# A change to a kernel

A Trainium2 kernel in raw Bass. Each change is traced through the code before it is run; then its result is given, and at the end why.

## The inputs

From the reference program:

~~~python
kernel_name = 'mk_flamingo_gated_d2_seqx_r8_b06e83'
~~~

The reference program's inputs, by name, type and shape:

~~~text
x: float32 [8, 256, 128]
ctx_1024: float32 [8, 512, 128]
g_xattn: float32 [2]
g_ffn: float32 [2]
L0_xattn_Wq: float32 [128, 128]
L0_xattn_bq: float32 [128]
L0_xattn_Wk: float32 [128, 128]
L0_xattn_bk: float32 [128]
L0_xattn_Wv: float32 [128, 128]
L0_xattn_bv: float32 [128]
L0_xattn_Wo: float32 [128, 128]
L0_xattn_bo: float32 [128]
L0_ffn_gate_w: float32 [8, 128]
L0_ffn_gate_b: float32 [8]
L0_ffn_w1: float32 [8, 512, 128]
L0_ffn_b1: float32 [8, 512]
L0_ffn_w2: float32 [8, 128, 512]
L0_ffn_b2: float32 [8, 128]
L1_xattn_sa_wq: float32 [128, 128]
L1_xattn_sa_bq: float32 [128]
L1_xattn_sa_wk: float32 [128, 128]
L1_xattn_sa_bk: float32 [128]
L1_xattn_sa_wv: float32 [128, 128]
L1_xattn_sa_bv: float32 [128]
L1_xattn_ln1_g: float32 [128]
L1_xattn_ln1_b: float32 [128]
L1_xattn_ca_wq: float32 [128, 128]
L1_xattn_ca_bq: float32 [128]
L1_xattn_ca_wk: float32 [128, 128]
L1_xattn_ca_bk: float32 [128]
L1_xattn_ca_wv: float32 [128, 128]
L1_xattn_ca_bv: float32 [128]
L1_xattn_ln2_g: float32 [128]
L1_xattn_ln2_b: float32 [128]
L1_xattn_fc1_w: float32 [128, 512]
L1_xattn_fc1_b: float32 [512]
L1_xattn_fc2_w: float32 [512, 128]
L1_xattn_fc2_b: float32 [128]
L1_xattn_ln3_g: float32 [128]
L1_xattn_ln3_b: float32 [128]
L1_ffn_g1: float32 [128]
L1_ffn_g2: float32 [128]
L1_ffn_wq: float32 [128, 128]
L1_ffn_wk: float32 [128, 32]
L1_ffn_wv: float32 [128, 32]
L1_ffn_wo: float32 [128, 128]
L1_ffn_gate: float32 [128, 4]
L1_ffn_w1: float32 [4, 128, 384]
L1_ffn_w2: float32 [4, 384, 128]
L1_ffn_w3: float32 [4, 128, 384]
~~~

## The kernel

This version passes the check below. Parts that the changes do not touch are left out, as marked.

~~~python
from contextlib import ExitStack
import numpy as np
import concourse.bass as bass
import concourse.mybir as mybir
from concourse.alu_op_type import AluOpType as ALU
F32 = mybir.dt.float32
BF16 = mybir.dt.bfloat16
ACT = mybir.ActivationFunctionType
AX = mybir.AxisListType
P = 128
D = 128
B = 8
SQ = 256
QT = SQ // P
SC = 512
HEADS = 16
HD = D // HEADS
PARTS = 3
ROWS = PARTS * PARTS * HD
MROW = ROWS
KROWS = MROW + PARTS
GH = 4
NG = HEADS // GH
VW = 32
SCALE = float(HD) ** -0.5
RING = 9
TWO_ONES = float(np.array(0x3F803F80, np.uint32).view(np.float32))
BIG = -1.0e30
E0, H0 = 8, 512
HALF = B // 2
GT = HALF * QT
TILE = 256
NT = HALF * SQ // TILE + E0 - 1
WRING = 4
WCOLS = 2 * H0 + H0 // P + D
E1, H1 = 4, 384
T1 = H1 // P
HF = 512
BLK = 512
NBLK = B * SQ // BLK
BT = BLK // P
EPS = 1e-5
EPS_RMS = 1.1920928955078125e-07
class Att:
    def __init__(self, name, keys, own_kv, rope, wo, tail):
        self.name, self.keys, self.own_kv, self.rope, self.wo, self.tail = name, keys, own_kv, rope, wo, tail
        self.kt = keys // P
        self.slots = HEADS * self.kt * SQ // 1024
        self.hps = HEADS // self.slots
        self.gs = self.slots // NG
        self.lead = 2 * self.gs + 1
        self.avs = self.kt // 2
    def units(self, s):
        return 1 if self.rope and s % self.gs else 2
ATTS = [
    Att("att0", SC, False, False, True, "gate"),
# ... lines 57 to 60 left out
N = len(ATTS) * B
RUNS = [(0, N)]
def att(n):
    return ATTS[n // B]
def run_of(n):
    return next((lo, hi) for lo, hi in RUNS if lo <= n < hi)
MISC_KINDS = ("xT", "q", "k", "v", "maxT", "ctx", "aT", "proj", "nT", "f.back", "f.nT", "m0.gate", "m0.rank",
              "m0.xT", "m0.down", "m1.gate", "m1.down")
E_KINDS = ("E", "m0.h", "f.h", "m1.h")
def post_items(n):
    a = att(n)
    if n < B and n % HALF == HALF - 1:
        return {4: [("ctx", n, 0)], 5: [("ctx", n, 1)], 6: [("aT", n, None)], 7: [("proj", n, None)],
                9: [("apply", n, None)], 10: [("nT", n, None)]}
    it = {6: [("ctx", n, 0)], 7: [("ctx", n, 1)], 15: [("nT", n, None)]}
    if a.wo:
        it[8] = [("aT", n, None)]
        it[10 if a.rope else 11] = [("proj", n, None)]
        it[12 if a.rope else 14] = [("apply", n, None)]
    else:
        it[8] = [("resid", n, None)]
        it[10] = [("center", n, None)]
        it[13] = [("apply", n, None)]
    return it
def s_units(n, s, u):
    out = [("S", n, (s, u))]
    a = att(n)
    gs = a.gs
    if u == a.units(s) - 1 and s % gs == gs - 1:
        out.append(("maxsplit", n, s // gs))
    return out
def s_plan(lo, hi):
    plan = {(n, s): [] for n in range(lo, hi) for s in range(att(n).slots)}
    plan[None] = []
    for n in range(lo, hi):
        a = att(n)
        for t in range(a.slots):
            at = t - a.lead
            if at >= 0:
                plan[(n, at)].append((n, t))
            elif n == lo:
                plan[None].append((n, t))
            else:
                p = att(n - 1)
# ... lines 105 to 108 left out
                else:
                    at = p.slots + at
                plan[(n - 1, at)].append((n, t))
    return plan
def ffn_items():
    it = {}
    def put(n, p, *steps):
        it.setdefault((n, p), []).extend(steps)
    for i in range(NBLK):
        n = 2 * B + 2 * i + 3
        put(n, 2, ("f.load", i, None))
        put(n, 5, ("f.h", i, 0))
        put(n, 6, ("f.h", i, 1))
        put(n, 12, ("f.down", i, None))
        put(n, 13, ("f.back", i, None))
        put(n, 14, ("f.stat", i, 0))
        put(n, 15, ("f.center", i, None))
        put(n + 1, 0, ("f.scale", i, None))
        put(n + 1, 2, ("f.gate", i, None))
        put(n + 1, 3, ("f.stat", i, 1))
        put(n + 1, 4, ("f.store", i, 0))
        put(n + 1, 5, ("f.again", i, None))
        put(n + 1, 6, ("f.stat", i, 2))
        put(n + 1, 7, ("f.store", i, 1))
        put(n + 1, 8, ("f.rms", i, None))
        put(n + 1, 11, ("f.nT", i, None))
        put(n + 1, 12, ("f.store", i, 2))
    for i in range(NBLK - 1):
        n = 3 * B + 2 * i + 3
        put(n, 3, ("m1.xload", i, None))
        if i < 2:
            put(n, 4, ("m1.load", i, None))
        put(n, 8, ("m1.gate", i, None))
        for k in range(5):
            put(n, 9 + k, ("m1.choose", i, k))
    return it
def moe0_items():
    it = {}
    def put(n, p, *steps):
        it.setdefault((n + p // 16, p % 16), []).extend(steps)
    put(0, 5, ("m0.const", 0, None))
    for k in range(2 * NT):
        put(1, 4 + 2 * k, ("m0.fill", k // NT, k % NT))
    for b in range(B):
        if b % HALF < HALF - 1:
            put(b + 2, 3, ("m0.gate", b, None))
            for k in range(3):
                put(b + 2, 5 + k, ("m0.choose", b, k))
            put(b + 2, 9, ("m0.rank", b, None))
    for g in range(B // HALF):
        last = HALF * g + HALF - 1
        n = last + 1
        put(n, 11, ("m0.gate", last, None))
        for k in range(3):
            put(n, 12, ("m0.choose", last, k))
        put(n, 13, ("m0.rank", last, None))
        for k in range(3):
            put(n, 14 + k, ("m0.plan", g, k))
        put(n, 16, ("m0.wload", g, 0))
        for j in range(GT):
            put(n, 16 + j // 2, ("m0.scatter", g, j))
        for k in range(1, WRING):
            put(n, 20, ("m0.wload", g, k))
        put(n, TILES_AT[g] - 2, ("m0.xload", g, 0), ("m0.xload", g, 1))
        for k in range(NT):
            p = TILES_AT[g] + k
            if k + WRING < NT:
                put(n, p + 3 + g, ("m0.wload", g, k + WRING))
            if k + 2 < NT:
                put(n, p + 1, ("m0.xload", g, k + 2))
        p = TILES_AT[g] + NT + 3
        m = B + HALF * g
        put(n, p, ("loadx", m, None))
        put(n, p + 1, ("loadx", m + 1, None))
        put(n, p + 2, ("xstat", m, None))
        put(n, p + 4, ("xapply", m, None))
        put(n, p + 5, ("xT", m, None), ("xstore", m, None))
        put(n, p + 6, ("q", m, None), ("qsplit", m, None), ("xstat", m + 1, None))
        put(n, p + 7, ("k", m, None), ("ksplit", m, 0))
        put(n, p + 8, ("qstore", m, None))
        put(n, p + 9, ("kstore", m, None))
    return it
def tile_items():
    it = {}
    for g in range(B // HALF):
        n = HALF * g + HALF
        for x in range(NT + 2):
            p = TILES_AT[g] + x
            it[(n + p // 16, p % 16)] = [(kind, g, x - lag) for lag, kind in ((1, "m0.h"), (2, "m0.down"), (0, "m0.xT"))
                                         if 0 <= x - lag < NT]
    return it
def expert_steps(k):
    def place(x):
        return x // (E1 * T1), (x // T1 % E1, x % T1)
    steps = []
    if 1 <= k <= NBLK * E1 * T1:
        steps.append(("m1.mul",) + place(k - 1))
    if k < NBLK * E1 * T1:
        steps.append(("m1.h",) + place(k))
    if k > T1 and k % T1 == 1:
        i, (e, _) = place(k - T1 - 1)
        steps.append(("m1.down", i, e))
        if e == E1 - 1:
            steps.append(("m1.store", i, None))
            if i + 2 < NBLK:
                steps.append(("m1.load", i + 2, None))
    return steps
def sends_near(n):
    return n < 2 * B and n % HALF == HALF - 1 and n > HALF
def sends_beside(n, arg):
    return n <= 2 * B - HALF + 1 and n % HALF == 1 and n > HALF and arg >= 2
def opens_half(n):
    return B <= n < 2 * B and n % HALF == 0
FFN_ITEMS = ffn_items()
TILES_AT = (24, 26)
MOE0_ITEMS = moe0_items()
TILE_ITEMS = tile_items()
QUARTERS = 4
QH = HEADS // QUARTERS
PARTS_AT = (0, 3, 7, 11)
WEIGHTS_AT = B + HALF - 1
def body(n, plan):
    a = att(n)
    lo, hi = run_of(n)
    items = {p: [] for p in range(16)}
    def put(p, *steps):
        items[p] += list(steps)
    put(1, ("maxT", n, 1))
    if n + 1 < hi:
        for hf in range(QUARTERS):
            put((3, 4, 7, 11)[hf] if opens_half(n + 1) else PARTS_AT[hf], ("loadqk", n + 1, hf))
    if n > lo:
        put(2, ("loadres", n - 1, None))
    put(4 if a.rope else 5, ("maxT", n, 2))
    put(8 if a.rope else 9, ("maxT", n, 3))
    if n + 1 < hi:
        put(13, ("maxT", n + 1, 0))
    if n + 2 < hi and not opens_half(n + 2):
        if n + 2 < 2 * B:
            put(0, ("xapply", n + 2, None))
            put(1, ("xT", n + 2, None))
            if n + 2 >= B:
                put(2, ("xstore", n + 2, None))
        long_k = att(n + 2).kt > 2
        put(2, ("q", n + 2, None), ("qsplit", n + 2, None))
        put(4, ("k", n + 2, None), ("ksplit", n + 2, 0))
        put(5, ("qstore", n + 2, None))
        if long_k:
            put(6, ("ksplit", n + 2, 1))
        put(10 if long_k else 9, ("kstore", n + 2, None))
    if n > lo:
        for p, st in post_items(n - 1).items():
            put(p, *st)
    if n + 1 < hi:
        put(12 if a.rope else 10, ("v", n + 1, None))
    if n + 3 < hi:
        if n + 3 < 2 * B and not (n + 3 >= B and (n + 3) % HALF < 2):
            put(8, ("loadx", n + 3, None))
            put(14, ("xstat", n + 3, None))
        if not B <= n + 3 < 2 * B:
            put(12, ("loadin", n + 3, None))
    for k in range(2):
        if 0 <= 2 * (n - WEIGHTS_AT) + k < 2 + 3 * E1:
            put((6, 12)[k], ("weights", n, 2 * (n - WEIGHTS_AT) + k))
    for p in range(16):
        put(p, *MOE0_ITEMS.get((n, p), ()))
        put(p, *FFN_ITEMS.get((n, p), ()))
    out = []
    per = 16 // a.slots
    for s in range(a.slots):
        ahead = [(m, t, u) for m, t in plan[(n, s)] for u in range(att(m).units(t))]
        units = [s_units(*x) for x in ahead]
        product = []
        if s >= a.gs:
            product = [("AV", n, (s // a.gs - 1, x)) for x in range(a.avs) if (x + 1) * a.gs // a.avs - 1 == s % a.gs]
        elif n > lo:
            p = att(n - 1)
# ... lines 286 to 303 left out
def weave(units, chunks):
    rest = chunks[1:]
    if not units:
        units = [[]]
    last, gaps = len(units) - 1, max(1, len(rest) - 1)
    out = list(chunks[0])
    for k, unit in enumerate(units):
        out += unit
        for i, chunk in enumerate(rest):
            if (2 * i * last + gaps) // (2 * gaps) == k:
                out += chunk
    return out
def project(n):
    steps = [("q", n, None), ("qsplit", n, None), ("k", n, None), ("ksplit", n, 0)]
    if att(n).kt > 2:
        steps.append(("ksplit", n, 1))
    return steps
def start_steps(plan):
    out = [("loadx", 0, None), ("loadin", 0, None), ("loadx", 1, None), ("loadin", 1, None)]
    out += [("k", 0, None), ("xstat", 0, None), ("ksplit", 0, 0), ("xapply", 0, None), ("xstat", 1, None)]
    out += [("xT", 0, None), ("q", 0, None), ("qsplit", 0, None), ("ksplit", 0, 1)]
    out += [("kstore", 0, None), ("qstore", 0, None)] + [("loadqk", 0, hf) for hf in range(QUARTERS)] + [("late", 0, None)]
    out += [("xapply", 1, None), ("xT", 1, None), ("v", 0, None)] + project(1) + [("tables", 0, None)]
    out += [("loadx", 2, None)]
    for k, (n, s) in enumerate(plan[None]):
        for u in range(2):
            out += s_units(n, s, u)
        if k == att(0).gs:
            out += [("maxT", 0, 0), ("qstore", 1, None), ("kstore", 1, None), ("loadin", 2, None)]
    return out + [("xstat", 2, None)]
def moe1_steps():
    n, last = N - 1, NBLK - 1
# ... lines 336 to 346 left out
def all_steps():
    out = []
    for lo, hi in RUNS:
        plan = s_plan(lo, hi)
        out += start_steps(plan)
        for n in range(lo, hi):
            out += body(n, plan)
    return out + moe1_steps()
STEPS = all_steps()
def count(kinds, last=lambda st: True):
    at = {}
    for st in STEPS:
        if st[0] in kinds and last(st):
            at[st] = len(at)
    return at
BANKS = 7
# ... lines 363 to 371 left out
        elif st[0] in MISC_KINDS:
# ... lines 373 to 381 left out
BANK = banks()
GROUP = count(("AV", "f.down"), lambda st: st[0] != "AV" or st[2][1] == att(st[1]).avs - 1)
def group(n, g):
    return GROUP[("AV", n, (g, att(n).avs - 1))]
def heads_half(n, h):
    return (("E", n, h // att(n).hps - 1), 1)
def ring_users():
    user = {}
    for st, c in RING_AT.items():
        if st[0] == "E":
            g = st[2] // att(st[1]).gs
            user[c] = ("av", group(st[1], g) + 1)
        elif st[0] == "f.h":
            user[c] = ("av", GROUP[("f.down", st[1], None)] + 1)
        else:
            user[c] = ("bank", ("m1.down", st[1], st[2][0]))
    return user
RING_AT = count(("E", "f.h", "m1.h"))
USER = ring_users()
IN_PER = {"att0": 16, "att1": 0, "att2": 32, "att3": 16}
OUT_PER = {"att0": 16, "att1": 32, "att2": 32, "att3": 32}
def in_count(n):
    return sum(IN_PER[att(m).name] for m in range(n % 2, n + 1, 2))
def out_count(n):
    return sum(OUT_PER[att(m).name] for m in range(n % 2, n + 1, 2))
def program(nc, dram, outs):
    es = ExitStack()
    with es:
        def sb(name, shape, dt=F32):
            return es.enter_context(nc.sbuf_tensor(name, shape, dt))
        def sem(name):
            return es.enter_context(nc.semaphore(name))
        def scratch(name, shape, dt=F32):
            return nc.dram_tensor(name, shape, dt, kind="Internal").ap()
        T = B * SQ
# ... lines 417 to 423 left out
        def k_parts(par, keys):
            flat = k_scr[par][0:PARTS * PARTS * P * keys]
            return flat.rearrange("(t p c) -> t p c", t=PARTS * PARTS, p=P)
        RES = {"att0": ("x", "x1"), "att1": ("z", "y1"), "att2": ("y1", "y2"), "att3": ("z4", "u")}
        NEXT = {"att1": "att2", "att2": "ffn", "att3": "moe1"}
        def batch_rows(name, b):
            return rows[name].rearrange("(b t p) d -> b p t d", p=P, t=QT)[b]
        def block_rows(name, i):
            return rows[name][i * BLK:(i + 1) * BLK, :].rearrange("(t p) d -> p t d", p=P)
        ps = es.enter_context(nc.psum_tensor("ps", [P, BANKS, 512], F32))
        av_ps = es.enter_context(nc.psum_tensor("av_ps", [P, 512], F32))
# ... lines 435 to 437 left out
        WI = {n: i for i, n in enumerate(("att0_q", "att0_k", "att0_v", "att0_o", "att1_q", "att1_k", "att1_v",
# ... lines 439 to 441 left out
        VI = {n: i for i, n in enumerate(("att0_bo", "att0_bv", "att1_bv", "att2_bv", "att1_g", "att1_b",
                                          "att2_g", "att2_b", "ffn_g", "ffn_b", "g1", "att3_g"))}
        cols = sb("cols", [P, 8])
        CI = {n: i for i, n in enumerate(("att0_q", "att0_k", "att1_q", "att1_k", "att2_q", "att2_k", "fc2_b"))}
# ... lines 446 to 448 left out
        GI = {"att0": 0, "ffn": 1, "moe0": 2, "moe1": 3}
# ... lines 450 to 470 left out
        def k_heads(keys):
            return Kst2[:, :, 0:HEADS * keys].rearrange("p a (h c) -> p a h c", h=HEADS)
# ... lines 473 to 475 left out
        OT = sb("OT", [P, 2, NG, SQ])
        xr = sb("xr", [P, 2, QT, D])
        xn = sb("xn", [P, QT, D])
        inT = sb("inT", [P, 2, SQ])
# ... lines 480 to 499 left out
        def norm_set(name, t):
            return {"stats": sb(f"{name}_stats", [P, t, 6]), "mv": sb(f"{name}_mv", [P, t, 2]),
                    "rin": sb(f"{name}_rin", [P, t]), "rstd": sb(f"{name}_rstd", [P, t])}
        LX, LA, LF = norm_set("lx", QT), norm_set("la", QT), norm_set("lf", BT)
        FB = sb("FB", [P, 6, BLK])
        def as_rows(buf):
            return buf.rearrange("p (t d) -> p t d", t=BT)
# ... lines 507 to 599 left out
        FIRST = 16 * 3
        VECS = 16
        LATE = 16 * 7
        W1 = 16 * (2 + 3 * E1)
        Y_EVEN, Y_ODD = (NT + 1) // 2, NT // 2
        def k_stores(n):
            return 16 * (PARTS * (n // 2 + 1) - (0 if n % 2 else PARTS - 1))
        def qk_loads(n):
            return 16 * (2 * (n // 2 + 1) + (0 if n % 2 else PARTS - 1))
        def bank(st):
            return ps[:, BANK[st][0], :]
        def filled(st):
            return bank_filled[BANK[st][0]]
        def drained(st):
            return bank_drained[BANK[st][0]]
        def uses(st):
            return BANK[st][1] + 1
        def wait_filled(eng, st):
            eng.wait_ge(filled(st), uses(st))
        def wait_drained(eng, st):
            eng.wait_ge(drained(st), uses(st))
        def m0_tile(g, k):
            return g * (Y_ODD if k % 2 else Y_EVEN) + k // 2
        def w_uses(g, k):
            return g * len(range(k % WRING, NT, WRING)) + k // WRING
        def f_stat(i, s):
            return 3 * i + s + 1
        block = es.enter_context(nc.Block())
        @block.sync
        def _(sp):
            def first(dst, src):
                sp.dma_start(dst, src).then_inc(first_loaded, 16)
            def late(dst, src):
                sp.dma_start(dst, src).then_inc(late_loaded, 16)
            def step(kind, n, arg):
                if kind in ("late", "loadx", "loadin", "qstore", "kstore", "loadqk", "maxT", "loadres", "nT", "weights", "xstore"):
                    att_step(kind, n, arg)
                elif kind == "m0.const":
                    sp.dma_start(m0c[:, :], dram["m0c"]).then_inc(m0c_loaded, 16)
                elif kind == "m0.fill":
                    sp.dma_start(xs_rows[n][arg * TILE:(arg + 1) * TILE, :], dram["blank"]).then_inc(blank_stored, 16)
                elif kind == "m0.xload":
                    if arg == 0:
                        sp.wait_ge(m0_sent, 16 * GT * (n + 1))
                    if m0_tile(n, arg):
                        prev = (n, arg - 2) if arg >= 2 else (n - 1, NT - 1 if (NT - 1) % 2 == arg else NT - 2)
                        wait_filled(sp, ("m0.xT",) + prev)
                    src = xs_rows[n][arg * TILE:(arg + 1) * TILE, :].rearrange("(t p) d -> p t d", p=P)
                    sp.dma_start(xs_in[:, arg % 2, :, :], src).then_inc(m0_xin[arg % 2], 16)
                elif kind == "m0.down":
                    wait_drained(sp, (kind, n, arg))
                    dst = ys_rows[n][arg * TILE:(arg + 1) * TILE, :].rearrange("(t p) d -> p t d", p=P)
                    sp.dma_start(dst, ys_out[:, arg % 2, :, :]).then_inc(m0_ystored[arg % 2], 16)
                elif kind == "f.load":
                    for m in (2 * B + 2 * n, 2 * B + 2 * n + 1):
                        sp.wait_ge(out_stored[m % 2], out_count(m))
                        sp.wait_ge(x_stored[m % 2], 16 * (B // 2))
                    if n:
                        sp.wait_ge(f_stored, 48 * n)
                    sp.dma_start(f_x, feat["ffn"][:, n * BLK:(n + 1) * BLK]).then_inc(f_loaded, 16)
                    sp.dma_start(f_res, block_rows("y2", n)).then_inc(f_loaded, 16)
                    sp.dma_start(f_res2, block_rows("x2", n)).then_inc(f_loaded, 16)
                elif kind == "f.store":
                    if arg == 0:
                        sp.wait_ge(f_stats, f_stat(n, 1))
                        sp.dma_start(block_rows("x3", n), f_res2).then_inc(f_stored, 16)
                    elif arg == 1:
                        sp.wait_ge(f_stats, f_stat(n, 2))
                        sp.dma_start(block_rows("z4", n), f_res).then_inc(f_stored, 16)
                    else:
                        wait_drained(sp, ("f.nT", n, None))
                        sp.dma_start(feat["att3"][:, n * BLK:(n + 1) * BLK], fT).then_inc(f_stored, 16)
                elif kind == "m1.xload":
                    for m in (3 * B + 2 * n, 3 * B + 2 * n + 1):
                        sp.wait_ge(out_stored[m % 2], out_count(m))
                    if n < 2:
                        sp.wait_ge(f_stored, 48 * NBLK)
                    else:
                        sp.wait_ge(q_split, N)
                        sp.wait_ge(k_split, N)
                    sp.dma_start(m1_x[n], feat["moe1"][:, n * BLK:(n + 1) * BLK]).then_inc(m1_xin[n], 16)
                elif kind == "m1.load":
                    par = n % 2
                    if n < 2:
                        sp.wait_ge(f_stored, 48 * NBLK)
                    else:
                        sp.wait_ge(m1_stored[par], 16 * (n // 2))
                    for m in (3 * B + 2 * n, 3 * B + 2 * n + 1):
                        sp.wait_ge(out_stored[m % 2], out_count(m))
                    sp.dma_start(m1_res[par], block_rows("u", n)).then_inc(m1_loaded[par], 16)
                    sp.dma_start(m1_res2[par], block_rows("x3", n)).then_inc(m1_loaded[par], 16)
                elif kind == "m1.store":
                    sp.wait_ge(m1_made, n + 1)
                    sp.dma_start(block_rows("out", n), m1_res2[n % 2]).then_inc(m1_stored[n % 2], 16)
            def att_step(kind, n, arg):
# ... lines 695 to 703 left out
                elif kind == "weights":
# ... lines 705 to 709 left out
                    else:
                        k = arg - 2
                        dst, src = ((w1_1, "w1_1"), (w3_1, "w3_1"), (w2_1, "w2_1"))[k // E1]
                        sp.dma_start(dst[:, k % E1], dram[src][:, k % E1]).then_inc(w1_loaded, 16)
                elif kind == "loadx":
                    if n >= 2:
                        sp.wait_ge(x_normed, n - 1)
# ... lines 717 to 725 left out
                elif kind == "loadin":
# ... lines 727 to 732 left out
                    if a.name != "att0":
                        src = feat[a.name].rearrange("p (b c) -> b p c", c=SQ)
                        sp.dma_start(inT[:, par, :], src[b]).then_inc(in_loaded[par], 16)
                    if not a.own_kv:
                        sp.dma_start(ctxT[:, par, :], dram["ctxT"][b]).then_inc(in_loaded[par], 16)
                elif kind == "qstore":
                    sp.wait_ge(q_split, n + 1)
                    if n >= 2:
# ... lines 741 to 743 left out
                    for t in range(PARTS):
                        src = qp[:, t, :].unsqueeze(1).to_broadcast([P, PARTS, SQ])
                        sp.dma_start(dst[:, t, :, :], src).then_inc(q_stored[par], 16)
                elif kind == "kstore":
                    sp.wait_ge(k_split, n + 1)
                    dst = k_parts(par, a.keys).rearrange("(r t) p c -> p r t c", r=PARTS)
# ... lines 750 to 775 left out
                elif kind == "nT":
# ... lines 777 to 781 left out
                    if a.name in NEXT:
                        dst = feat[NEXT[a.name]].rearrange("p (b c) -> b p c", c=SQ)
                        sp.dma_start(dst[b], nT[:, :]).then_inc(out_stored[par], 16)
            att_step("loadx", 0, None)
            first(ident[:, :], dram["ident"])
            first(wts[:, 0:4, :], dram["wts"][0:4].rearrange("w p d -> p w d"))
            first(cols[:, :], dram["cols"])
            att_step("loadin", 0, None)
            att_step("loadx", 1, None)
            att_step("loadin", 1, None)
            sp.dma_start(Kst[MROW:MROW + PARTS, :, :, :].bitcast(F32).rearrange("p a h c -> p (a h c)"), dram["ones"]) \
# ... lines 793 to 803 left out
        def _(po):
            made = [0]
            def counted(instruction):
                made[0] += 1
                instruction.then_inc(pool_made, 1)
            def settled():
                po.wait_ge(pool_made, made[0])
# ... lines 811 to 813 left out
            def split(src, parts, r, c0, c1, sem_in, need):
                po.wait_ge(sem_in, need)
                counted(po.tensor_copy(parts[:, 0, c0:c1], src[:, c0:c1]))
                settled()
                counted(po.tensor_tensor(r[:, c0:c1], src[:, c0:c1], parts[:, 0, c0:c1], ALU.subtract))
                settled()
                counted(po.tensor_copy(parts[:, 1, c0:c1], r[:, c0:c1]))
                settled()
                return po.tensor_tensor(parts[:, 2, c0:c1], r[:, c0:c1], parts[:, 1, c0:c1], ALU.subtract)
            def rsqrt(L, t, rms):
                mv, rin, rstd = L["mv"], L["rin"], L["rstd"]
                if rms:
                    counted(po.tensor_tensor(rin[:, 0:t], mv[:, 0:t, 0], mv[:, 0:t, 0], ALU.mult))
                    settled()
                    counted(po.tensor_tensor(rin[:, 0:t], rin[:, 0:t], mv[:, 0:t, 1], ALU.add))
                    settled()
                    counted(po.tensor_tensor(rin[:, 0:t], rin[:, 0:t], epss[:, 1, 0:t], ALU.add))
                else:
                    counted(po.tensor_tensor(rin[:, 0:t], mv[:, 0:t, 1], epss[:, 0, 0:t], ALU.add))
                settled()
                return po.tensor_tensor(rstd[:, 0:t], rin[:, 0:t], nhalf[:, 0:t], ALU.pow)
            def step(kind, n, arg):
                if kind == "qsplit" and n and not sends_near(n):
                    po.wait_ge(q_split, n)
                    po.wait_ge(q_stored[1 - n % 2], 48 * ((n + 1) // 2))
                    split(qf, qp, rq, 0, SQ, q_ready, n + 1).then_inc(q_split, 1)
                elif kind == "ksplit" and not sends_near(n):
                    po.wait_ge(k_split, n)
                    if n >= 1:
                        po.wait_ge(k_stored[1 - n % 2], k_stores(n - 1))
                    last = split(kf, kp, rk, SQ * arg, SQ * arg + SQ, k_ready, n + 1)
                    if arg == att(n).kt // 2 - 1:
                        last.then_inc(k_split, 1)
                    else:
                        counted(last)
                elif kind == "maxsplit" and not sends_beside(n, arg):
                    a, g = att(n), NG * n + arg
                    last_slot = (arg + 1) * a.gs - 1
                    po.wait_ge(max_split, g)
                    wait_drained(po, ("S", n, (last_slot, a.units(last_slot) - 1)))
                    if g >= 4:
# ... lines 855 to 864 left out
                    po.tensor_tensor(dst[:, :, 2, :], r3, dst[:, :, 1, :], ALU.subtract).then_inc(max_split, 1)
                elif kind == "xstat":
                    po.wait_ge(x_rstd, n)
                    po.wait_ge(x_stats, n + 1)
# ... lines 869 to 873 left out
                elif kind == "f.stat":
                    po.wait_ge(f_rstd, f_stat(n, arg) - 1)
                    po.wait_ge(f_stats, f_stat(n, arg))
                    rsqrt(LF, BT, arg == 2).then_inc(f_rstd, 1)
                elif kind == "m0.wload":
                    po.wait_ge(m0_planned, 2 * n + 1)
                    if arg >= WRING:
# ... lines 881 to 884 left out
                    po.indirect_dma_start(out=w_0[:, arg % WRING, :], out_offset=None, in_=dram["w_0"], in_offset=index) \
                        .then_inc(m0_win[arg % WRING], 16)
                elif kind == "m0.scatter":
                    po.wait_ge(m0_planned, 2 * n + 2)
                    po.wait_ge(blank_stored, 16 * 2 * NT)
                    index = bass.IndirectOffsetOnAxis(ap=ypos[:, n, arg:arg + 1], axis=0)
                    po.indirect_dma_start(out=xs_rows[n], out_offset=index, in_=zg[:, arg, :], in_offset=None) \
                        .then_inc(m0_sent, 16)
                elif kind == "loadx" and n >= B:
                    par, g = n % 2, (n - B) // HALF
                    po.wait_ge(m0_ystored[0], 16 * Y_EVEN * (g + 1))
# ... lines 896 to 908 left out
        def _(act):
# ... lines 910 to 913 left out
            def prob_free(st):
                if RING_AT[st] >= RING:
                    which, need = USER[RING_AT[st] - RING]
                    if which == "av":
                        act.wait_ge(av_filled, need)
                    else:
                        act.wait_ge(filled(need), uses(need))
            def step(kind, n, arg):
                st = (kind, n, arg)
                if kind == "E":
                    a = att(n)
                    prob_free(st)
                    w = SQ + P if a.rope else 2 * SQ
                    for half in range(2):
                        x = (st, half)
# ... lines 929 to 934 left out
                elif kind == "tables":
                    act.wait_ge(tables_loaded, 16 * 3)
                    act.activation(tg[:, :], gates[:, :], ACT.Tanh)
                    act.activation(maskb[:, :, :], mask_f, ACT.Copy).then_inc(tables_made, 1)
                elif kind == "xT":
                    act.wait_ge(filled(st), uses(st))
                    act.activation(inT[:, n % 2, :], bank(st)[:, 0:SQ], ACT.Copy).then_inc(drained(st), 1)
                elif kind == "q" and not att(n).rope:
                    act.wait_ge(filled(st), uses(st))
                    if n >= 1:
# ... lines 945 to 949 left out
                    act.sem_inc(drained(st), 1)
                elif kind == "k" and not att(n).rope:
                    keys = att(n).keys
                    act.wait_ge(filled(st), uses(st))
# ... lines 954 to 977 left out
                elif kind == "m0.gate" and n == 0:
                    act.wait_ge(m0c_loaded, 16)
                    act.activation(below[:, :], below_f, ACT.Copy).then_inc(below_made, 1)
                elif kind == "m0.xT":
                    act.wait_ge(filled(st), uses(st))
                    if arg >= 2:
# ... lines 984 to 1024 left out
        def _(ve):
# ... lines 1026 to 1029 left out
            def stats_of(L, src, t):
                ve.drain()
                for i in range(t):
                    ve.bn_stats(L["stats"][:, i, :], src[:, i, :])
                ve.drain()
                for i in range(t):
                    last = ve.bn_aggr(L["mv"][:, i, :], L["stats"][:, i, :])
                return last
            def apply_norm(L, dst, src, t):
                for i in range(t):
                    last = ve.tensor_scalar(dst[:, i, :], src[:, i, :], L["mv"][:, i, 0:1], L["rstd"][:, i:i + 1],
                                            ALU.subtract, ALU.mult)
                return last
            def center_gain(L, dst, src, gain, t):
                for i in range(t):
                    ve.scalar_tensor_tensor(out=dst[:, i, :], in0=src[:, i, :], scalar=L["mv"][:, i, 0:1],
                                            in1=vecs[:, VI[gain], :], op0=ALU.subtract, op1=ALU.mult)
            def scale_shift(L, dst, src, shift, t):
                for i in range(t):
                    last = ve.scalar_tensor_tensor(out=dst[:, i, :], in0=src[:, i, :], scalar=L["rstd"][:, i:i + 1],
                                                   in1=vecs[:, VI[shift], :], op0=ALU.mult, op1=ALU.add)
                return last
            def scale_rms(L, dst, src, gain, t):
                for i in range(t):
                    last = ve.scalar_tensor_tensor(out=dst[:, i, :], in0=src[:, i, :], scalar=L["rstd"][:, i:i + 1],
                                                   in1=vecs[:, VI[gain], :], op0=ALU.mult, op1=ALU.mult)
                return last
            def over(v, t):
                return vecs[:, VI[v], :].unsqueeze(1).to_broadcast([P, t, D])
            def split(src, parts, r, cs, sem_in, need):
                ve.wait_ge(sem_in, need)
                ve.tensor_copy(parts[:, 0, cs], src[:, cs])
                ve.drain()
                ve.tensor_tensor(r[:, cs], src[:, cs], parts[:, 0, cs], ALU.subtract)
                ve.drain()
                ve.tensor_copy(parts[:, 1, cs], r[:, cs])
                ve.drain()
                return ve.tensor_tensor(parts[:, 2, cs], r[:, cs], parts[:, 1, cs], ALU.subtract)
            def gate_of(name):
                return tg[:, GI[name]:GI[name] + 1]
# ... lines 1070 to 1086 left out
            def step(kind, n, arg):
                if kind[0:3] == "m0.":
                    moe0_step(kind, n, arg)
                elif kind[0:2] == "f.":
                    ffn_step(kind, n, arg)
                elif kind[0:3] == "m1.":
                    moe1_step(kind, n, arg)
                else:
                    att_step(kind, n, arg)
            def att_step(kind, n, arg):
                st, a, par = (kind, n, arg), att(n), n % 2
                if kind == "S":
# ... lines 1099 to 1103 left out
                    if a.kt == 4:
                        h = s
                        ve.tensor_reduce(nmax[:, g, u, h % GH:h % GH + 1], bank(st), AX.X, ALU.max,
                                         negate=True).then_inc(drained(st), 1)
                    elif a.rope:
                        k = s % a.gs * a.units(0) + u
                        dst = nmax[:, g, 1, 2 * k - 2:2 * k] if k else nmax[:, g, 0, :]
                        ve.tensor_reduce(dst, bank(st).rearrange("p (h k) -> p h k", h=2 if k else GH), AX.X,
                                         ALU.max, negate=True).then_inc(drained(st), 1)
                    else:
                        h = 2 * s + u
                        ve.tensor_reduce(nmax[:, g, :, h % GH:h % GH + 1],
                                         bank(st).rearrange("p (t k) -> p t k", t=QT), AX.X, ALU.max,
                                         negate=True).then_inc(drained(st), 1)
                elif kind == "xstat":
                    ve.wait_ge(x_loaded[par], 16 * (n // 2 + 1))
                    if n >= B:
                        ve.wait_ge(y_back[par], 16 * QT * ((n - B) // 2 + 1))
                        ve.scalar_tensor_tensor(out=xr[:, par, :, :], in0=yg[:, par, :, :], scalar=gate_of("moe0"),
                                                in1=xr[:, par, :, :], op0=ALU.mult, op1=ALU.add)
                    stats_of(LX, xr[:, par, :, :], QT).then_inc(x_stats, 1)
                elif kind == "xapply":
                    ve.drain()
                    ve.wait_ge(x_rstd, n + 1)
                    if n:
                        wait_filled(ve, ("xT", n - 1, None))
                    if n > B:
                        ve.wait_ge(z_stored, 16 * (n - B))
                    apply_norm(LX, xn, xr[:, par, :, :], QT).then_inc(x_normed, 1)
                elif kind == "tables":
                    ve.wait_ge(tables_made, 1)
                elif kind == "qsplit" and n == 0:
                    split(qf, qp, rq, slice(0, SQ), q_ready, 1).then_inc(q_split, 1)
                elif kind == "qstore" and sends_near(n):
                    ve.wait_ge(q_split, n)
                    ve.wait_ge(q_stored[1 - par], 48 * ((n + 1) // 2))
                    split(qf, qp, rq, slice(0, SQ), q_ready, n + 1).then_inc(q_split, 1)
                elif kind == "kstore" and sends_near(n):
                    ve.wait_ge(k_split, n)
                    ve.wait_ge(k_stored[1 - par], k_stores(n - 1))
                    split(kf, kp, rk, slice(0, a.keys), k_ready, n + 1).then_inc(k_split, 1)
                elif kind == "maxsplit" and sends_beside(n, arg):
                    g = NG * n + arg
                    ve.wait_ge(max_split, g)
                    ve.wait_ge(rows_landed[arg % 2], 16 * (g // 2) - 16)
                    src = nmax[:, arg, :, :]
                    r3 = mres[:, 0, :].rearrange("p (a b) -> p a b", a=QT)
                    dst = mparts[:, arg, :, :, :]
                    ve.drain()
                    ve.tensor_copy(dst[:, :, 0, :], src)
                    ve.drain()
                    ve.tensor_tensor(r3, src, dst[:, :, 0, :], ALU.subtract)
# ... lines 1156 to 1158 left out
                    ve.tensor_tensor(dst[:, :, 2, :], r3, dst[:, :, 1, :], ALU.subtract).then_inc(max_split, 1)
                elif kind in ("q", "k") and a.rope:
                    first = 0 if kind == "q" else 2
                    dst, ready, done = (qf, q_ready, q_split) if kind == "q" else (kf, k_ready, k_split)
# ... lines 1163 to 1170 left out
                elif kind == "v":
# ... lines 1172 to 1178 left out
                    for t in range(a.kt):
                        if a.rope:
                            last = ve.tensor_copy(dst[:, t], src[:, t])
                        else:
# ... lines 1183 to 1233 left out
            def moe0_step(kind, n, arg):
# ... lines 1235 to 1248 left out
                elif kind == "m0.rank":
# ... lines 1250 to 1265 left out
                    ve.tensor_reduce(rank[:, j:j + QT], got, AX.X, ALU.add)
                elif kind == "m0.plan":
                    ve.drain()
                    if arg == 0:
# ... lines 1270 to 1341 left out
                    def wide(v):
                        return v[:, :].unsqueeze(2).to_broadcast(bc)
# ... lines 1344 to 1396 left out
        def _(pe):
            pe.wait_ge(consts_made, 1)
            def step(kind, n, arg):
                st = (kind, n, arg)
                if st in BANK:
                    bank_free(st)
                if kind[0:3] == "m0.":
                    moe0_step(kind, n, arg)
                elif kind[0:2] == "f.":
                    ffn_step(kind, n, arg)
                elif kind[0:3] == "m1.":
                    moe1_step(kind, n, arg)
                else:
                    att_step(kind, n, arg)
            def bank_free(x):
                if BANK[x][1]:
                    pe.wait_ge(drained(x), BANK[x][1])
            def turn(dst, src, tiles):
                for t in range(tiles):
                    last = pe.transpose(dst[:, t * P:t * P + P], src(t), ident[:, :])
                return last
            def att_step(kind, n, arg):
                st, a, par = (kind, n, arg), att(n), n % 2
                Ks = k_heads(a.keys)
                if kind == "S":
# ... lines 1422 to 1424 left out
                    if a.kt == 4:
                        last = pe.matmul(bank(st), Qst[0:ROWS, par, s, u * P:u * P + P], Ks[0:ROWS, par, s, :],
                                         start=True, stop=True)
                    elif a.rope:
                        g, k = s // a.gs, s % a.gs * a.units(0) + u
                        heads, t, w = (range(2 * k - 2, 2 * k), 1, SQ) if k else (range(GH), 0, P)
# ... lines 1431 to 1442 left out
                elif kind == "E":
# ... lines 1444 to 1448 left out
                    for half in range(2):
                        x = (st, half)
                        bank_free(x)
                        for u in range(2):
                            h, t = arg * a.hps + (2 * half + u) // a.kt, (2 * half + u) % a.kt
                            o = bank(x)[:, u * SQ:(u + 1) * SQ]
                            if a.rope and t == 1:
                                o = bank(x)[:, u * SQ:u * SQ + P]
                                pe.matmul(o, Ks[0:KROWS, par, h, P:SQ], Qst[0:KROWS, par, h, P:SQ], start=True,
# ... lines 1458 to 1460 left out
                            last = pe.matmul(o, Ks[0:KROWS, par, h, t * P:t * P + P], Qst[0:KROWS, par, h, :],
                                             start=True, stop=not a.rope)
                            if a.rope:
                                last = pe.matmul(o[:, 0:P], identb[:, :], maskb[:, 1, :], start=False, stop=True)
                        last.then_inc(filled(x), 1)
                elif kind == "AV":
# ... lines 1467 to 1471 left out
                    for t in range(t0 * a.kt // a.avs, (t0 + 1) * a.kt // a.avs):
                        for hh in range(GH):
                            h = GH * g + hh
                            place, off = RING_AT[("E", n, h // a.hps)] % RING, (h % a.hps) * a.kt + t
                            w = P if a.rope and t == 1 else SQ
                            last = pe.matmul(av_ps[VW * hh:VW * hh + VW, SQ - w:SQ], Vx[:, par, t, h, :],
                                             prob[:, place, off * SQ:off * SQ + w], start=(t == 0),
                                             stop=(t == a.kt - 1))
                    if t0 == a.avs - 1:
                        last.then_inc(av_filled, 1)
                elif kind == "tables":
                    pe.wait_ge(tables_made, 1)
                elif kind == "xT":
                    pe.wait_ge(x_normed, n + 1)
                    turn(bank(st), lambda t: xn[:, t, :], QT).then_inc(filled(st), 1)
                elif kind in ("q", "k"):
                    if kind == "q" or n == 0:
                        pe.wait_ge(in_loaded[par], in_count(n))
                    if ("xT", n, None) in BANK and kind == "q":
                        wait_drained(pe, ("xT", n, None))
                    if kind == "q" or a.own_kv:
                        src, w = inT[:, par, :], SQ
                    else:
                        src, w = ctxT[:, par, 0:a.keys], a.keys
                    last = pe.matmul(bank(st)[:, 0:w], wts[:, WI[f"{a.name}_{kind}"], :], src, start=True, stop=True)
                    if a.rope:
                        last = pe.matmul(bank(st)[:, w:2 * w], wts[:, WI[f"{a.name}_{kind}s"], :], src, start=True,
                                         stop=True)
                    last.then_inc(filled(st), 1)
                elif kind == "v":
                    kv = inT if a.own_kv else ctxT
                    for t in range(a.kt):
                        last = pe.matmul(bank(st)[:, t * D:t * D + D], kv[:, par, t * P:t * P + P],
                                         wts[:, WI[a.name + "_v"], :], start=True, stop=True)
                    last.then_inc(filled(st), 1)
                elif kind == "maxT":
                    pe.wait_ge(max_split, NG * n + arg + 1)
# ... lines 1509 to 1529 left out
            def moe0_step(kind, n, arg):
# ... lines 1531 to 1539 left out
                elif kind == "m0.rank":
# ... lines 1541 to 1548 left out
                    pe.matmul(total, onesb[:, :], ohb[:, 1, :], start=False, stop=True).then_inc(filled(st), 1)
                elif kind == "m0.xT":
                    pe.wait_ge(m0_xin[arg % 2], 16 * (m0_tile(n, arg) + 1))
                    turn(bank(st), lambda t: xs_in[:, arg % 2, t, :], QT).then_inc(filled(st), 1)
                elif kind == "m0.h":
                    pe.wait_ge(m0_win[arg % WRING], 16 * (w_uses(n, arg) + 1))
                    wait_drained(pe, ("m0.xT", n, arg))
                    for half in range(2):
                        x = (st, half)
# ... lines 1558 to 1625 left out
def kernel(**inputs):
# ... lines 1627 to 1681 left out
    dram = {n: nc.dram_tensor(f"in_{n}", v.shape, mybir.dt.from_np(v.dtype), kind="ExternalInput").ap()
            for n, v in host.items()}
    out = nc.dram_tensor("out", (B * SQ, D), F32, kind="ExternalOutput").ap()
# ... lines 1685 to 1688 left out
~~~

## The check

Each version is built for the chip and then run in the instruction-level simulator with its race detector on. The run must end, and the outputs must be finite and agree with the reference within bounds. A version can fail by a data race, a semaphore race, a deadlock, NaN or inf, wrong values, a read of memory that it has not written, or a refusal by the build. The simulator fills memory that was never written with NaN and refuses most reads of bytes that still belong to an earlier tile. The race detector takes semaphore waits and drains, with what follows from them, as order. Queue order serves between TensorE's matmuls and transposes, except in the row-tile case below; on another engine it does not order a compute instruction's write after an earlier compute instruction's read, whatever the distance. It also counts as data races, when nothing orders them, two engines on one PSUM bank and 32-partition quadrant, reads included; two matmuls from different row tiles of one tiling mode into one bank and quadrant; and two Pool instructions in which different Q7 cores both read or both write the same 16 partitions, the cores being counted from each operand's start partition. A wait on an engine's compute instruction covers its earlier compute instructions. Most reads of SBUF or PSUM bytes last written under another tensor's name are refused, padding included.

## Change 1, to the kernel above

~~~diff
--- before.py
+++ after.py
@@ -163,12 +163,12 @@
             put(n, 12, ("m0.choose", last, k))
         put(n, 13, ("m0.rank", last, None))
         for k in range(3):
-            put(n, 14 + k, ("m0.plan", g, k))
-        put(n, 16, ("m0.wload", g, 0))
+            put(n, 13, ("m0.plan", g, k))
+        put(n, 14, ("m0.wload", g, 0))
         for j in range(GT):
-            put(n, 16 + j // 2, ("m0.scatter", g, j))
+            put(n, 14 + j // 2, ("m0.scatter", g, j))
         for k in range(1, WRING):
-            put(n, 20, ("m0.wload", g, k))
+            put(n, 18, ("m0.wload", g, k))
         put(n, TILES_AT[g] - 2, ("m0.xload", g, 0), ("m0.xload", g, 1))
         for k in range(NT):
             p = TILES_AT[g] + k
@@ -183,10 +183,9 @@
         put(n, p + 2, ("xstat", m, None))
         put(n, p + 4, ("xapply", m, None))
         put(n, p + 5, ("xT", m, None), ("xstore", m, None))
-        put(n, p + 6, ("q", m, None), ("qsplit", m, None), ("xstat", m + 1, None))
-        put(n, p + 7, ("k", m, None), ("ksplit", m, 0))
-        put(n, p + 8, ("qstore", m, None))
-        put(n, p + 9, ("kstore", m, None))
+        put(n, p + 6, ("k", m, None), ("ksplit", m, 0), ("q", m, None), ("qsplit", m, None))
+        put(n, p + 7, ("xstat", m + 1, None))
+        put(n, p + 8, ("qstore", m, None), ("kstore", m, None))
     return it
 def tile_items():
     it = {}
@@ -213,14 +212,16 @@
             if i + 2 < NBLK:
                 steps.append(("m1.load", i + 2, None))
     return steps
+def plans(n):
+    return 0 < n <= B and n % HALF == 0
 def sends_near(n):
     return n < 2 * B and n % HALF == HALF - 1 and n > HALF
 def sends_beside(n, arg):
-    return n <= 2 * B - HALF + 1 and n % HALF == 1 and n > HALF and arg >= 2
+    return HALF < n < 2 * B - HALF and (n % HALF == 1 and arg >= 1 or n % HALF == HALF - 1 and arg == 0)
 def opens_half(n):
     return B <= n < 2 * B and n % HALF == 0
 FFN_ITEMS = ffn_items()
-TILES_AT = (24, 26)
+TILES_AT = (26, 26)
 MOE0_ITEMS = moe0_items()
 TILE_ITEMS = tile_items()
 QUARTERS = 4
@@ -260,11 +261,11 @@
         for p, st in post_items(n - 1).items():
             put(p, *st)
     if n + 1 < hi:
-        put(12 if a.rope else 10, ("v", n + 1, None))
+        put(12 if a.rope or plans(n) else 10, ("v", n + 1, None))
     if n + 3 < hi:
         if n + 3 < 2 * B and not (n + 3 >= B and (n + 3) % HALF < 2):
-            put(8, ("loadx", n + 3, None))
-            put(14, ("xstat", n + 3, None))
+            put(5 if plans(n) else 8, ("loadx", n + 3, None))
+            put(11 if plans(n) else 14, ("xstat", n + 3, None))
         if not B <= n + 3 < 2 * B:
             put(12, ("loadin", n + 3, None))
     for k in range(2):
@@ -833,7 +834,7 @@
                 settled()
                 return po.tensor_tensor(rstd[:, 0:t], rin[:, 0:t], nhalf[:, 0:t], ALU.pow)
             def step(kind, n, arg):
-                if kind == "qsplit" and n and not sends_near(n):
+                if kind == "qsplit" and n and not (sends_near(n) or opens_half(n)):
                     po.wait_ge(q_split, n)
                     po.wait_ge(q_stored[1 - n % 2], 48 * ((n + 1) // 2))
                     split(qf, qp, rq, 0, SQ, q_ready, n + 1).then_inc(q_split, 1)
@@ -1134,7 +1135,7 @@
                     ve.wait_ge(tables_made, 1)
                 elif kind == "qsplit" and n == 0:
                     split(qf, qp, rq, slice(0, SQ), q_ready, 1).then_inc(q_split, 1)
-                elif kind == "qstore" and sends_near(n):
+                elif kind == "qstore" and (sends_near(n) or opens_half(n)):
                     ve.wait_ge(q_split, n)
                     ve.wait_ge(q_stored[1 - par], 48 * ((n + 1) // 2))
                     split(qf, qp, rq, slice(0, SQ), q_ready, n + 1).then_inc(q_split, 1)
@@ -1487,7 +1488,7 @@
                 elif kind in ("q", "k"):
                     if kind == "q" or n == 0:
                         pe.wait_ge(in_loaded[par], in_count(n))
-                    if ("xT", n, None) in BANK and kind == "q":
+                    if ("xT", n, None) in BANK and kind == ("k" if opens_half(n) else "q"):
                         wait_drained(pe, ("xT", n, None))
                     if kind == "q" or a.own_kv:
                         src, w = inT[:, par, :], SQ
~~~

### Trace

1. The diff, hunk by hunk.
 - `moe0_items`, top: the `m0.plan` steps move from 14..16 to 13, `m0.wload` 0 and the scatters start at 14, and wloads 1..3 go to 18. Touched: `m0_planned`, `m0_sent`, `w_0`, `zg`, `ypos`.
 - `moe0_items`, end: for m = 8 and 12 the order becomes k, ksplit, q, qsplit at p+6, xstat(m+1) at p+7, both stores at p+8.
 - `plans(n)` is new and is true for n = 4 and 8. `sends_beside` changes, so maxsplit changes engine (`mparts`, `mres`, `max_split`). `TILES_AT[0]` goes from 24 to 26.
 - `body`: for n = 4 and 8, `v` goes to 12, loadx(n+3) to 5 and xstat(n+3) to 11.
 - Pool and Vector: the q split for n = 8 and 12 moves to Vector, in the `qstore` step (`qf`, `qp`, `rq`, `q_split`).
 - TensorE: the `xT` drained wait moves to `k` for n = 8 and 12.

2. Positions. NT = 4*256/256 + 8 - 1 = 11.
 - With g=0, n=4, p = 26+11+3 = 40, so loadx(8) is in body 6 at position 8 and loadx(9) at 9. Then xstat(8) is at 10, xapply(8) at 12, xT and xstore at 13, k and q at 14, xstat(9) at 15. Offset 48 puts the stores in body 7, position 0.
 - `loadqk` of 8 is at (3, 4, 7, 11) of body 7, after the stores.
 - With g=1, p is again 40 from n=8: body 10 position 8 up to body 11 position 0, and loadqk(12) starts at 3.

3. Does xapply(9) still follow its statistics? `put(0, ("xapply", n + 2, None))` in body 7 follows xstat(9) in body 6, position 15. It waits `x_rstd` 10 and `z_stored` 16; xstore(8) at 13 gives the latter. `LX` is single, but xapply(8) at 12 precedes xstat(9), whose `stats_of` opens with `ve.drain()`. Pool writes `rstd` after `x_stats`. For g=1 the same holds with 13 and 12. This closes.

4. Does k(8) read `inT` too early? It takes `src = inT[:, par, :]` because att1 loads nothing (`IN_PER` is 0) and uses own keys. The condition now gives `wait_drained(pe, ("xT", 8, None))` at k. q(8) has no such wait but follows k in TensorE's program order, and the waiting sequencer has passed that wait. Could q(8) or q(12) be emitted anywhere before k? `body` excludes them by `not opens_half(n + 2)`, and `project` covers 1 only. For 9..11 and 13..15, q still precedes k and carries the wait. `in_loaded` is not needed by k there, since no DMA writes `inT` before att2.

5. The q split on Vector, n=8. It waits `q_split` 8, which Vector's own split(7) supplies at qstore(7) in body 5. That wait also covers the engines' earlier reads of `rq` and `parts`, so the new writes are ordered after those. It then waits `q_stored[1]` >= 48*(9//2) = 192, the four stores of 1, 3, 5, 7 at 48 each. With n=12 it waits `q_split` 12 from split(11), also Vector, and `q_stored[1]` >= 288, six stores. Inside `split` a drain follows each producer.
 Pool skips exactly the same n: `not (sends_near(n) or opens_half(n))`. Thus one increment per n remains.
 Pool's qsplit(9), body 7 position 2, waits `q_split` 9, given at position 0. SP's qstore(8) waits 9 in the same step, and Vector does not need that store. No cycle.

6. k split of 8 stays on Pool, before the q split. Could its scratch meet Vector's? `rk` and `rq` are separate names, and n=0 already had Pool on k and Vector on q. It waits `k_split` 8 from Vector's kstore(7) in body 5, and `k_stored[1]` for 7. SP's kstore(8) waits `k_split` 9. Closed.

7. `sends_beside` now holds for n = 5 and 9 with arg 1..3, and n = 7 and 11 with arg 0. Is the wait `16 * (g // 2) - 16` right for the new args?
 - `mparts[:, arg]` was last used by g-4. In its parity that is entry g//2 - 2, so its landing count is g//2 - 1, times 16. The formula fits every arg.
 - (5,1): g=21, wait 144 on `rows_landed[1]`, nine odd groups 1..17. Group 17 is (4,1), whose maxT is at body 4 position 1.
 - (7,0): g=28, wait 208 on `rows_landed[0]`, groups 0..24. Group 24 is (6,0), maxT at body 5 position 13.
 - (11,0): g=44, wait 336, up to group 40.
 Could a newer row DMA fill the count? For arg 1, g-2 is (4,3) at body 4 position 9, before the split near slot 14. For the old arg 3, g-2 is (5,1) at body 5 position 1, before slot 6. The distance is alike, so the new args add no new overlap pattern; the SP lines of maxT are left out.

8. Shared scratch in those splits. `mres[:, 0, :]` is overwritten after `ve.wait_ge(max_split, g)`, which the previous split's last instruction meets, whether on Pool or Vector. `nmax` is Vector's own output, and `ve.drain()` precedes the read. Pool still needs no gap: its next g waits `max_split` g. For n=13 all four groups are now in the general Pool branch, with its own drained wait. The waits around Vector's first S write of a group are left out.

9. Planning. In body 4 position 13, rank(3) is listed before plan 0, 1, 2; plan opens with `ve.drain()`. wload(0,0) at 14 waits `m0_planned` 1 and the scatters wait 2; these follow the plan steps. The fills end at 1*16+4+42 = 62, body 3 position 14, before the scatters. Scatters end at 14+3 = 17, body 5 position 1, and xload is at 24 with `m0_sent` 128. `zg` of batch 4 is remade by apply(4) at body 5 position 14, later than the scatters as before.

10. The tiles of g=0. h(k) is at 26+k+1, down(k) at 26+k+2, wload(k+4) at 26+k+3, and h(k+4) at 26+k+5. The last down, k=10, is at 38; loadx(8) at 40 waits all even `m0_ystored`. The shift keeps each relative distance. Bank choice is in `banks`, partly left out, and is recomputed from `STEPS`.

11. Body 4 and 8 moves. v(5) at 12 is put before loadin(7) at 12, so SP's overwrite of `ctxT[:, 1]` stays later in the list. In body 8, v(9) reads `inT[:, 1]`; ACT writes it for xT(11) after that xT is filled, and TensorE completes v(9) first. The Trainium skill's TensorE page says matmuls complete in program order. loadx(7) at 5 needs `x_normed` 6, given by position 0 of body 4. loadx(11) needs 10, given by xapply(10) at position 0 of body 8. xstat at 11 follows and xapply comes in the next body.

12. Weighing: no wait points to a later step, every moved split keeps one increment, and the counts fit. The riskiest new access is Vector's overwrite of `mparts[:, arg]` for arg 0 and 1, closed by `ve.wait_ge(rows_landed[arg % 2], 16 * (g // 2) - 16)`. The residual risk lies in the unprinted waits on `nmax` and in bank assignment. The forecast is a pass.

Verdict before the run: it passes the check (chance of passing: 82 in 100).

### Result

The version passed the check. It also gave the right result on a Trainium2 chip.

## Why change 1 passed

A near version failed with a data race:

~~~text
RaceCondition: Single-core race (core 0)
WRITE(inT) without proper synchronization with prior op READ(inT) which is PE instruction #2245, but this WRITE is only synchronized with PE instructions through #2238.
Prior Instruction I-15332 :  PE Matmult wait:S[bank_drained5]>=117 out=[dt.float32@ps_set+2560:[[3584, 128], [1, 256]]] in=[dt.float32@inT_set:[[512, 128], [1, 256]], dt.float32@wts_set+640:[[2048, 128], [1, 128]]] start_tensor_calc=True stop_tensor_calc=True tile_size=(128, 128) tile_position=(0, 0)  update:S[bank_filled5]++1
[cut]
~~~

From that version to this one:

~~~diff
--- before.py
+++ after.py
@@ -1489,5 +1489,5 @@
                     if kind == "q" or n == 0:
                         pe.wait_ge(in_loaded[par], in_count(n))
-                    if ("xT", n, None) in BANK and kind == "q":
+                    if ("xT", n, None) in BANK and kind == ("k" if opens_half(n) else "q"):
                         wait_drained(pe, ("xT", n, None))
                     if kind == "q" or a.own_kv:
~~~

Hunk 2 puts `("k", m, None)` before `("q", m, None)` for m = 8 and 12. att1 uses its own keys, so both matmuls read `inT[:, par, :]`, which ScalarE writes in its `xT` step. TensorE's earlier `xT` transposes only fill the bank, and TensorE's program order alone does not wait for the ScalarE copy.

The changed line, `if ("xT", n, None) in BANK and kind == ("k" if opens_half(n) else "q"):`, puts `wait_drained` in front of the first reader. q follows on the same queue and is covered. For 9 to 11 and 13 to 15, q still comes first and carries the wait.

The near version kept `kind == "q"`. Its message names a matmul that reads `inT_set` with no offset, so parity 0, and `wts_set+640`. 640/128 = 5, which is `att1_k` in the printed `WI` order. The matmul's only printed wait is on `bank_drained5`. The unordered write is synchronized with TensorE only through #2238, before the read at #2245; it is likely ScalarE's `xT` copy for batch 8 or 12, since the message does not print that instruction. The kernel before the change had q first, and its wait protected k.

The rule is in the code's semaphores and the message: a read must be ordered behind the other engine's write, by semaphore waits or drains and what follows from them.

The trace in hindsight. The forecast was right. Step 4 decided it: it found the `xT` wait at k, q covered behind it, and the other batches unaffected.

Step 11 is false at "loadx(7) at 5 needs `x_normed` 6, given by position 0 of body 4" and at "given by xapply(10)". Each `xapply` adds one, so 6 comes from xapply(5) in body 3 and 10 from xapply(9) in body 7.

Step 12 named `mparts` as the riskiest access, while the near failure was on `inT`.

Steps 7, 8 and 10 leaned on left-out lines: the SP lines of `maxT`, the waits on `nmax`, and `banks`. The passing run settles those doubts for the simulator. The chip run gave the right result.

To carry over. When two reads of one buffer on an engine swap order, check that the wait for the other engine's write moves to whichever read now comes first, for each batch whose order changed.
